# A change to a kernel

A Trainium2 kernel in raw Bass. Each change is traced through the code before it is run; then its result is given, and at the end why.

## The inputs

The reference program's inputs, by name, type and shape:

~~~text
x: float32 [16, 128, 1024]
ctx_4096: float32 [16, 128, 1024]
g_xattn: float32 [2]
g_ffn: float32 [2]
L0_ffn_base_W: float32 [1024, 1024]
L0_ffn_base_b: float32 [1024]
L0_ffn_router_W: float32 [15, 1024]
L0_ffn_router_b: float32 [15]
L0_ffn_A: float32 [8, 16, 1024]
L0_ffn_B: float32 [8, 1024, 16]
L0_ffn_expert_map: int32 [15]
L1_ffn_W: float32 [1024, 1024]
L1_ffn_b: float32 [1024]
L1_ffn_A: float32 [8, 1024, 16]
L1_ffn_B: float32 [8, 16, 1024]
L1_ffn_p_scores: float32 [8]
~~~

## The kernel

This version passes the check below. Parts that the changes do not touch are left out, as marked.

~~~python
import numpy as np
import concourse.bass as bass
from concourse import mybir
from contextlib import ExitStack
FP = mybir.dt.float32
FR = mybir.dt.float32r
ALU = mybir.AluOpType
ACT = mybir.ActivationFunctionType
AX = mybir.AxisListType
B, L, D = 16, 128, 1024
P = 128
KT = D // P
HALF = 512
E, R = 8, 16
ER = E * R
NR = 2 * E - 1
AR = ER + NR + 1
TOPK = int(2 * np.log(L))
assert TOPK == 9
LN_EPS, EPS, C_CLAMP, LORA_SCALE = 1e-5, 1e-6, 0.5, 2.0
NEG, NEG_TEST = -3.0e38, -1.0e38
(F_CYC, F_CYC_V, F_NEG, F_NEG_V, I_CORR_A, I_CORR_B, I_CYC_A, I_CYC_B, I_NEG_A, I_NEG_B,
 IDENT, N_CONST) = range(12)
def constants():
    l = np.arange(L)
    f = np.arange(L // 2)
    cyc = 2 * np.pi * np.outer(f, l) / L
    neg = 2 * np.pi * np.outer(f + 0.5, l) / L
    fc = np.concatenate([np.cos(cyc), np.sin(cyc)])
    fc[L // 2] = np.cos(np.pi * l)
    fn = np.concatenate([np.cos(neg), np.sin(neg)])
    less_last = np.eye(L)
    less_last[:, L - 1] -= 1.0
    ca = 2.0 / L * np.concatenate([np.cos(cyc), np.cos(cyc)])
    ca[0] = 1.0 / L
    ca[L // 2] = np.cos(np.pi * l) / L
    cb = 2.0 / L * np.concatenate([-np.sin(cyc), np.sin(cyc)])
    cb[0] = cb[L // 2] = 0.0
    na = 2.0 / L * np.concatenate([np.cos(neg), np.cos(neg)])
    nb = 2.0 / L * np.concatenate([-np.sin(neg), np.sin(neg)])
    fc_v = fc @ less_last
    fc_v[0, L - 1] += 2 * L
    corr_a = ca.copy()
    corr_a[0] = 0.0
    mats = [fc.T, fc_v.T, fn.T, (fn @ less_last).T, corr_a, cb, ca / 2, -cb / 2, na / 2, -nb / 2, np.eye(L)]
    return np.ascontiguousarray(np.stack(mats, axis=1), dtype=np.float32)
class Chain:
    def __init__(self, eng, sem, per):
        self.eng, self.sem, self.per = eng, sem, per
    def begin(self, b):
        self.base, self.n = b * self.per, 0
    def add(self, ins):
        self.n += 1
        ins.then_inc(self.sem, 1)
    def wait(self):
        self.eng.wait_ge(self.sem, self.base + self.n)
    def end(self):
        assert self.n == self.per, (self.n, self.per)
def exact3(nc, out, stat, mov, start, stop):
    nc.tensor.matmul(out, stat[1], mov[0], start=start, stop=False)
    nc.tensor.matmul(out, stat[0], mov[1], start=False, stop=False)
    return nc.tensor.matmul(out, stat[0], mov[0], start=False, stop=stop)
def correlation_and_routed_ffn(nc, x, ctx_in, g_x, g_f, w_t, bias, ar_t, rb, b_t, emap, consts, x2_dram):
    ctx = ExitStack()
    with ctx:
        def sb(name, shape, dt=FP):
            return ctx.enter_context(nc.sbuf_tensor(name, shape, dt))
        def pb(name, cols):
            return ctx.enter_context(nc.psum_tensor(name, [P, cols], FP))
        def sem(name):
            return ctx.enter_context(nc.semaphore(name))
        cst = sb("cst", [P, N_CONST, P])
        xs = [sb(f"x_{s}", [P, D]) for s in range(2)]
        fh, fl = sb("f_hi", [P, I_CORR_A, P], FR), sb("f_lo", [P, I_CORR_A, P], FR)
        c = sb("ctx", [P, D])
        ch, cl = sb("ctx_hi", [P, D], FR), sb("ctx_lo", [P, D], FR)
        wh, wl = sb("w_hi", [P, KT, D], FR), sb("w_lo", [P, KT, D], FR)
        arh, arl = sb("ar_hi", [P, KT, AR], FR), sb("ar_lo", [P, KT, AR], FR)
        bh, bl = sb("b_hi", [P, D], FR), sb("b_lo", [P, D], FR)
        gbias = sb("gbias", [P, D])
        rbb = sb("router_bias", [P, NR])
        mapi = sb("expert_map", [P, NR], mybir.dt.int32)
        mapf = sb("expert_map_f", [P, NR])
        onehot = sb("onehot", [P, E, NR])
        gates = sb("gates", [P, 2])
        tg = sb("tanh_gates", [P, 2])
        pows = sb("pows", [P, 1])
        ln = sb("ln", [P, D])
        qh, ql = sb("q_hi", [P, D], FR), sb("q_lo", [P, D], FR)
        kc, kcs = sb("k_cyc", [P, D]), sb("k_cyc_swapped", [P, D])
        kn, kns = sb("k_neg", [P, D]), sb("k_neg_swapped", [P, D])
        pa, pbm = sb("prod_a", [P, D]), sb("prod_b", [P, D])
        pc, pd = sb("prod_c", [P, D]), sb("prod_d", [P, D])
        c1, c2 = sb("corr_less_8", [P, D]), sb("corr_less_9", [P, D])
        ew = sb("exp_w", [P, D])
        wm = sb("w_mask", [P, D])
        wth, wtl = sb("w_time_hi", [P, D], FR), sb("w_time_lo", [P, D], FR)
        mx = sb("top8", [P, KT, 8])
        mx9 = sb("next8", [P, KT, 8])
        nmx = sb("neg_max", [P, KT])
        md = sb("top_less_max", [P, KT, TOPK])
        me = sb("top_exp", [P, KT, TOPK])
        ms = sb("top_sum", [P, KT])
        x1 = [sb(f"x1_{s}", [P, D]) for s in range(2)]
        x2 = sb("x2", [P, D])
        yh, yl = sb("ln_x1_t_hi", [P, KT, P], FR), sb("ln_x1_t_lo", [P, KT, P], FR)
        bn0, bn1 = sb("bn_x", [P, 2, 6]), sb("bn_x1", [P, 2, 6])
        mv0, mv1 = sb("mean_var_x", [P, 2]), sb("mean_var_x1", [P, 2])
        rs0, rs1 = sb("rstd_x", [P, 1]), sb("rstd_x1", [P, 1])
        lg, lg2 = sb("logits", [P, NR]), sb("logits_less_8", [P, NR])
        lm = sb("logits_top8", [P, 8])
        nlm = sb("neg_logit_max", [P, 1])
        pe_, psum_ = sb("p_exp", [P, NR]), sb("p_sum", [P, 1])
        pinv = sb("p_inv", [P, 1])
        pm = sb("p_kept", [P, NR])
        poh = sb("p_onehot", [P, E, NR])
        ewt = sb("expert_w", [P, E])
        hw = sb("h_w", [P, ER])
        hth, htl = sb("h_t_hi", [P, P], FR), sb("h_t_lo", [P, P], FR)
        ps_f = pb("ps_ffn", D)
        ps_h = pb("ps_h", HALF)
        ps_c = [pb(f"ps_c{s}", D) for s in range(2)]
        ps_t = pb("ps_t", HALF)
        consts_in, gates_in, small_in, gbias_in = sem("consts_in"), sem("gates_in"), sem("small_in"), sem("gbias_in")
        x_in, c_in = [sem("x_in0"), sem("x_in1")], sem("c_in")
        f_hi, f_lo, c_hi, c_lo = sem("f_hi"), sem("f_lo"), sem("c_hi"), sem("c_lo")
        q_hi, q_lo, wt_hi, wt_lo = sem("q_hi"), sem("q_lo"), sem("wt_hi"), sem("wt_lo")
        stage_in = [sem(f"stage_in{n}") for n in range(KT + 3)]
        stage_hi, stage_lo = sem("stage_hi"), sem("stage_lo")
        swap_c, swap_n = sem("swap_c"), sem("swap_n")
        x2_out = sem("x2_out")
        setup_dve, tanh_done, pow_ready, gb_ready = sem("setup_dve"), sem("tanh_done"), sem("pow_ready"), sem("gb_ready")
        kc_mm, kn_mm, q_mm, corr_mm, wt_mm = sem("kc_mm"), sem("kn_mm"), sem("q_mm"), sem("corr_mm"), sem("wt_mm")
        wc_mm, wn_mm, out_mm = sem("wc_mm"), sem("wn_mm"), sem("out_mm")
        yt_mm, ar_mm, main_mm, ht_mm, lora_mm = sem("yt_mm"), sem("ar_mm"), sem("main_mm"), sem("ht_mm"), sem("lora_mm")
        kc_sb, kn_sb, e_done, te_done = sem("kc_sb"), sem("kn_sb"), sem("e_done"), sem("te_done")
        yt_hi, yt_lo, pexp, ht_hi, ht_lo = sem("yt_hi"), sem("yt_lo"), sem("pexp"), sem("ht_hi"), sem("ht_lo")
        q_ready, prod_ab, mx_ready, nd_ready = sem("q_ready"), sem("prod_ab"), sem("mx_ready"), sem("nd_ready")
        corr_read, ms_ready, scaled = sem("corr_read"), sem("ms_ready"), sem("scaled")
        wc_prod, wn_prod, x1_ready, y_ready = sem("wc_prod"), sem("wn_prod"), sem("x1_ready"), sem("y_ready")
        mv0_ready, mv1_ready, rs0_ready, rs1_ready = sem("mv0_ready"), sem("mv1_ready"), sem("rs0_ready"), sem("rs1_ready")
        w_ready, x1b_ready = sem("w_ready"), sem("x1b_ready")
        lm_ready, hw_ready, x2_ready = sem("lm_ready"), sem("hw_ready"), sem("x2_ready")
        dve_x, dve_y, dve_t, dve_r = sem("dve_x"), sem("dve_y1"), sem("dve_t"), sem("dve_r")
        pool_x, pool_y = sem("pool_x"), sem("pool_y1")
        SPLITS = [(w_t[k], D, wh[:, k, :], wl[:, k, :]) for k in range(KT)]
        SPLITS += [(b_t, D, bh[:, :], bl[:, :])]
        SPLITS += [(ar_t[:, 0:KT // 2, :], KT // 2 * AR, arh[:, 0:KT // 2, :], arl[:, 0:KT // 2, :]),
                   (ar_t[:, KT // 2:KT, :], KT // 2 * AR, arh[:, KT // 2:KT, :], arl[:, KT // 2:KT, :])]
        SPLITS_AT = (3, 6, 6)
        STAGES = [ew, wm, pa, pbm, pc, pd, x1[1], x1[0], x2, ew, wm]
        def staged(n):
            cols = SPLITS[n][1]
            v = STAGES[n][:, 0:cols]
            return v if cols == D else v.rearrange("p (k a) -> p k a", a=AR)
        block = ctx.enter_context(nc.Block())
        def fixed(b, below):
            return isinstance(b, int) and b < below
        def has_next(b):
            return not (isinstance(b, int) and b == B - 1)
        def cols(h):
            return slice(h * HALF, (h + 1) * HALF)
        def blocks(h):
            return range(h * KT // 2, (h + 1) * KT // 2)
        def blk(g):
            return slice(g * P, (g + 1) * P)
        def batches(eng, first, body, last):
            first()
            with eng.Fori(0, (B - 2) // 2) as p:
                for s in (1, 2):
                    body(p * 2 + s, s % 2, p + 1)
            body(B - 1, (B - 1) % 2, B // 2)
            last()
        @block.sync
        def _(sp):
            sp.dma_start(c[:, :], ctx_in[0]).then_inc(c_in, 16)
            sp.dma_start(xs[0][:, :], x[0]).then_inc(x_in[0], 16)
            sp.dma_start(cst[:, :, :], consts).then_inc(consts_in, 16)
            sp.dma_start(gates[:, 0:1], g_x[0:1].partition_broadcast(P)).then_inc(gates_in, 16)
            sp.dma_start(gates[:, 1:2], g_f[0:1].partition_broadcast(P)).then_inc(gates_in, 16)
            sp.dma_start(rbb[:, :], rb.partition_broadcast(P)).then_inc(small_in, 16)
            sp.dma_start(mapi[:, :], emap.partition_broadcast(P)).then_inc(small_in, 16)
            def load_stages(parts):
                for n in parts:
                    if n == 9:
                        sp.wait_ge(w_ready, 2)
                    if n == 10:
                        sp.wait_ge(wt_mm, 2)
                    sp.dma_start(staged(n), SPLITS[n][0]).then_inc(stage_in[n], 16)
            load_stages(range(0, 3))
            sp.dma_start(gbias[:, :], bias.partition_broadcast(P)).then_inc(gbias_in, 16)
            def swap_cyc(b):
                sp.wait_ge(kc_sb, b + 1)
                sp.dma_start(kcs[0:P // 2, :], kc[P // 2:P, :]).then_inc(swap_c, 16)
                sp.dma_start(kcs[P // 2:P, :], kc[0:P // 2, :]).then_inc(swap_c, 16)
            def swap_neg(b):
                sp.wait_ge(kn_sb, b + 1)
                sp.dma_start(kns[0:P // 2, :], kn[P // 2:P, :]).then_inc(swap_n, 16)
                sp.dma_start(kns[P // 2:P, :], kn[0:P // 2, :]).then_inc(swap_n, 16)
            def load_ctx(b):
                sp.wait_ge(c_lo, b)
                sp.dma_start(c[:, :], ctx_in[b]).then_inc(c_in, 16)
            def load_x(b, s):
                sp.wait_ge(x1_ready, 2 * (b - 1))
                sp.dma_start(xs[s][:, :], x[b]).then_inc(x_in[s], 16)
            def store(b):
                sp.wait_ge(x2_ready, b + 1)
                sp.dma_start(x2_dram[b], x2[:, :]).then_inc(x2_out, 16)
            swap_cyc(0)
            swap_neg(0)
            load_stages(range(3, 7))
            load_ctx(1)
            sp.dma_start(xs[1][:, :], x[1]).then_inc(x_in[1], 16)
            load_stages(range(7, len(SPLITS)))
            load_ctx(2)
            swap_cyc(1)
            load_x(2, 0)
            with sp.Fori(0, (B - 4) // 2) as p:
                for s in (1, 2):
                    b = p * 2 + s
                    swap_neg(b)
                    load_ctx(b + 2)
                    store(b - 1)
                    swap_cyc(b + 1)
                    load_x(b + 2, s % 2)
            swap_neg(B - 3)
            load_ctx(B - 1)
            store(B - 4)
            swap_cyc(B - 2)
            load_x(B - 1, 1)
            swap_neg(B - 2)
            store(B - 3)
            swap_cyc(B - 1)
            swap_neg(B - 1)
            store(B - 2)
            store(B - 1)
            sp.wait_ge(x2_out, 16 * B)
        @block.gpsimd
        def _(pool):
            chx, chy = Chain(pool, pool_x, 1), Chain(pool, pool_y, 1)
            nc.gpsimd.memset(pows[:, :], -0.5).then_inc(pow_ready, 1)
            def rstd(mv, rs, made, ready, ch, b):
                ch.begin(b)
                pool.wait_ge(made, b + 1)
                pool.nop(nofuse=True)
                ch.add(nc.gpsimd.tensor_scalar(rs[:, :], mv[:, 1:2], LN_EPS, None, ALU.add))
                ch.wait()
                nc.gpsimd.tensor_tensor(rs[:, :], rs[:, :], pows[:, :], ALU.pow).then_inc(ready, 1)
                ch.end()
            def x1_bias(b, s):
                if fixed(b, 1):
                    pool.wait_ge(gb_ready, 1)
                else:
                    pool.wait_ge(x2_out, 16 * b)
                nc.gpsimd.tensor_tensor(x2[:, :], x1[s][:, :], gbias[:, :], ALU.add).then_inc(x1b_ready, 1)
            def c_low(b):
                pool.wait_ge(c_hi, b + 1)
                nc.gpsimd.tensor_tensor(cl[:, :], c[:, :], ch[:, :].bitcast(FP), ALU.subtract).then_inc(c_lo, 1)
            def q_low(b):
                pool.wait_ge(q_hi, b + 1)
                nc.gpsimd.tensor_tensor(ql[:, :], ln[:, :], qh[:, :].bitcast(FP), ALU.subtract).then_inc(q_lo, 1)
            def first():
                pool.wait_ge(pow_ready, 1)
                c_low(0)
                rstd(mv0, rs0, mv0_ready, rs0_ready, chx, 0)
                q_low(0)
                c_low(1)
                rstd(mv0, rs0, mv0_ready, rs0_ready, chx, 1)
                q_low(1)
            def ffn(b, s):
                rstd(mv1, rs1, mv1_ready, rs1_ready, chy, b)
                x1_bias(b, s)
            def body(b, s, half_next):
                ffn(b - 1, 1 - s)
                if has_next(b):
                    c_low(b + 1)
                    rstd(mv0, rs0, mv0_ready, rs0_ready, chx, b + 1)
                    q_low(b + 1)
            batches(pool, first, body, lambda: ffn(B - 1, (B - 1) % 2))
        @block.scalar
        def _(act):
            def split_weights(part):
                for n in range(*part):
                    act.wait_ge(stage_in[n], 16)
                    nc.scalar.activation(SPLITS[n][2], staged(n), ACT.Copy).then_inc(stage_hi, 1)
            def c_high(b):
                act.wait_ge(c_in, 16 * (b + 1))
                if not fixed(b, 1):
                    act.wait_ge(kn_mm, b)
                nc.scalar.activation(ch[:, :], c[:, :], ACT.Copy).then_inc(c_hi, 1)
            def q_high(b):
                act.wait_ge(q_ready, b + 1)
                if not fixed(b, 1):
                    act.wait_ge(q_mm, b)
                nc.scalar.activation(qh[:, :], ln[:, :], ACT.Copy).then_inc(q_hi, 1)
            def kc_out(b, s):
                act.wait_ge(kc_mm, b + 1)
                if not fixed(b, 1):
                    act.wait_ge(wc_prod, 2 * b)
                    act.wait_ge(swap_c, 32 * b)
                nc.scalar.activation(kc[:, :], ps_c[s][:, :], ACT.Copy).then_inc(kc_sb, 1)
            def kn_out(b):
                act.wait_ge(kn_mm, b + 1)
                if not fixed(b, 1):
                    act.wait_ge(wn_prod, 2 * b)
                    act.wait_ge(swap_n, 32 * b)
                nc.scalar.activation(kn[:, :], ps_f[:, :], ACT.Copy).then_inc(kn_sb, 1)
            def corr_exp(b, s, h):
                act.wait_ge(mx_ready, 2 * b + h + 1)
                if not fixed(b, 1):
                    act.wait_ge(w_ready, 2 * b)
                for g in blocks(h):
                    ins = nc.scalar.activation(ew[:, blk(g)], ps_c[s][:, blk(g)], ACT.Exp, bias=nmx[:, g:g + 1])
                ins.then_inc(e_done, 1)
            def top_exp(b):
                act.wait_ge(nd_ready, b + 1)
                nc.scalar.activation(me[:, :, :], md[:, :, :], ACT.Exp).then_inc(te_done, 1)
            def scale_exp(b, h):
                act.wait_ge(ms_ready, b + 1)
                act.wait_ge(e_done, 2 * b + h + 1)
                for g in blocks(h):
                    ins = nc.scalar.activation(ew[:, blk(g)], ew[:, blk(g)], ACT.Copy, scale=ms[:, g:g + 1])
                ins.then_inc(scaled, 1)
            def wt_out(b, s, h):
                act.wait_ge(wt_mm, 2 * b + h + 1)
                if not fixed(b, 1):
                    act.wait_ge(wn_mm, b)
                nc.scalar.activation(wth[:, cols(h)], ps_c[s][:, cols(h)], ACT.Copy).then_inc(wt_hi, 1)
            def yt_out(b, s, h):
                act.wait_ge(yt_mm, 2 * b + h + 1)
                if not fixed(b, 1):
                    act.wait_ge(main_mm, b)
                nc.scalar.activation(yh[:, blocks(h).start:blocks(h).stop, :],
                                     ps_c[s][:, cols(h)].rearrange("p (k t) -> p k t", t=P),
                                     ACT.Copy).then_inc(yt_hi, 1)
            def router_exp(b):
                act.wait_ge(lm_ready, b + 1)
                nc.scalar.activation(pe_[:, :], lg[:, :], ACT.Exp, bias=nlm[:, 0:1],
                                     accum_out=psum_[:, 0:1]).then_inc(pexp, 1)
            def ht_out(b):
                act.wait_ge(ht_mm, b + 1)
                if not fixed(b, 1):
                    act.wait_ge(lora_mm, b)
                nc.scalar.activation(hth[:, :], ps_t[:, 0:P], ACT.Copy).then_inc(ht_hi, 1)
            def first():
# ... lines 346 to 350 left out
                nc.scalar.activation(tg[:, :], gates[:, :], ACT.Tanh).then_inc(tanh_done, 1)
                split_weights((0, 1))
                kc_out(0, 0)
                split_weights((1, SPLITS_AT[0]))
                kn_out(0)
                split_weights((SPLITS_AT[0], SPLITS_AT[1]))
                corr_exp(0, 0, 0)
                corr_exp(0, 0, 1)
# ... lines 359 to 364 left out
                q_high(1)
                split_weights((SPLITS_AT[1], len(SPLITS)))
                kc_out(1, 1)
            def body(b, s, half_next):
                yt_out(b - 1, 1 - s, 0)
                yt_out(b - 1, 1 - s, 1)
                corr_exp(b, s, 0)
                kn_out(b)
                corr_exp(b, s, 1)
                if has_next(b):
                    c_high(b + 1)
                router_exp(b - 1)
                top_exp(b)
                scale_exp(b, 0)
                scale_exp(b, 1)
                wt_out(b, s, 0)
                wt_out(b, s, 1)
                ht_out(b - 1)
                if has_next(b):
                    q_high(b + 1)
                    kc_out(b + 1, 1 - s)
            def last():
                yt_out(B - 1, (B - 1) % 2, 0)
                yt_out(B - 1, (B - 1) % 2, 1)
                router_exp(B - 1)
                ht_out(B - 1)
            batches(act, first, body, last)
        @block.vector
        def _(dve):
            chx, chy = Chain(dve, dve_x, 2), Chain(dve, dve_y, 2)
            cht, chr_ = Chain(dve, dve_t, 9), Chain(dve, dve_r, 8)
            def setup():
                n = [0]
                def step(ins):
                    n[0] += 1
                    ins.then_inc(setup_dve, 1)
# ... lines 401 to 409 left out
                dve.wait_ge(setup_dve, n[0])
            def split_weights(part):
                for n in range(*part):
                    dve.wait_ge(stage_hi, n + 1)
                    nc.vector.tensor_tensor(SPLITS[n][3], staged(n), SPLITS[n][2].bitcast(FP),
                                            ALU.subtract).then_inc(stage_lo, 1)
            def half_stats(src, bn, h, ch):
                ch.add(nc.vector.bn_stats(bn[:, h, :], src[:, cols(h)]))
            def stats(bn, mv, ready, ch):
                ch.wait()
                dve.nop(nofuse=True)
                nc.vector.bn_aggr(mv[:, :], bn[:, :, :]).then_inc(ready, 1)
                ch.end()
            def x_half_stats(b, s, half, h):
                if h == 0:
                    chx.begin(b)
                    dve.wait_ge(x_in[s], 16 * (half + 1))
                half_stats(xs[s], bn0, h, chx)
                if h == 1:
                    stats(bn0, mv0, mv0_ready, chx)
            def ln_x(b, s):
                dve.wait_ge(rs0_ready, b + 1)
                if not fixed(b, 2):
                    dve.wait_ge(yt_mm, 2 * (b - 1))
                nc.vector.tensor_scalar(ln[:, :], xs[s][:, :], mv0[:, 0:1], rs0[:, 0:1],
                                        ALU.subtract, ALU.mult).then_inc(q_ready, 1)
            def x1_half(b, s, h):
                dve.wait_ge(out_mm, 2 * b + h + 1)
                if not fixed(b, 2):
                    dve.wait_ge(x1b_ready, b - 1)
                nc.vector.scalar_tensor_tensor(x1[s][:, cols(h)], ps_c[s][:, cols(h)], tg[:, 0:1], xs[s][:, cols(h)],
                                               ALU.mult, ALU.add).then_inc(x1_ready, 1)
            def x1_half_stats(b, s, h):
                if h == 0:
                    chy.begin(b)
                dve.wait_ge(x1_ready, 2 * b + h + 1)
                half_stats(x1[s], bn1, h, chy)
                if h == 1:
                    stats(bn1, mv1, mv1_ready, chy)
            def ln_x1(b, s):
                dve.wait_ge(rs1_ready, b + 1)
                dve.wait_ge(q_lo, b + 2 if has_next(b) else B)
                nc.vector.tensor_scalar(ln[:, :], x1[s][:, :], mv1[:, 0:1], rs1[:, 0:1],
                                        ALU.subtract, ALU.mult).then_inc(y_ready, 1)
            def yt_low(b, s, h):
                dve.wait_ge(yt_hi, 2 * b + h + 1)
                part = slice(blocks(h).start, blocks(h).stop)
                nc.vector.tensor_tensor(yl[:, part, :], ps_c[s][:, cols(h)].rearrange("p (k t) -> p k t", t=P),
                                        yh[:, part, :].bitcast(FP), ALU.subtract).then_inc(yt_lo, 1)
            def products(b, s):
                dve.wait_ge(q_mm, b + 1)
                dve.wait_ge(kc_sb, b + 1)
                if not fixed(b, 1):
                    dve.wait_ge(w_ready, 2 * b)
                for h in range(2):
                    nc.vector.tensor_tensor(c1[:, cols(h)], ps_c[s][:, cols(h)], kc[:, cols(h)],
                                            ALU.mult).then_inc(prod_ab, 1)
                    if h == 0:
                        dve.wait_ge(swap_c, 32 * (b + 1))
                    nc.vector.tensor_tensor(c2[:, cols(h)], ps_c[s][:, cols(h)], kcs[:, cols(h)],
                                            ALU.mult).then_inc(prod_ab, 1)
            def top_8(b, s, h):
                dve.wait_ge(corr_mm, 2 * b + h + 1)
                dve.nop(nofuse=True)
                for g in blocks(h):
                    ins = nc.vector.max(mx[:, g, :], ps_c[s][:, blk(g)])
                cht.add(ins)
                cht.wait()
                nc.vector.tensor_scalar(nmx[:, blocks(h).start:blocks(h).stop],
                                        mx[:, blocks(h).start:blocks(h).stop, 0], -1.0, None,
                                        ALU.mult).then_inc(mx_ready, 1)
            def less_8(b, s, h):
                dve.wait_ge(e_done, 2 * b + h + 1)
                dve.nop(nofuse=True)
                for g in blocks(h):
                    ins = nc.vector.match_replace(c1[:, blk(g)], mx[:, g, :], ps_c[s][:, blk(g)], NEG)
                ins.then_inc(corr_read, 1)
            def ninth(b, h):
                dve.wait_ge(corr_read, 2 * b + h + 1)
                dve.nop(nofuse=True)
                for g in blocks(h):
                    ins = nc.vector.max(mx9[:, g, :], c1[:, blk(g)])
                cht.add(ins)
            def top_differences(b):
                cht.wait()
                cht.add(nc.vector.memset(mx9[:, :, 1:8], NEG))
                cht.add(nc.vector.tensor_tensor(md[:, :, 0:8], mx[:, :, :],
                                                mx[:, :, 0:1].to_broadcast([P, KT, 8]), ALU.subtract))
                nc.vector.tensor_tensor(md[:, :, 8:9], mx9[:, :, 0:1], mx[:, :, 0:1],
                                        ALU.subtract).then_inc(nd_ready, 1)
            def less_9(h):
                if h == 0:
                    cht.wait()
                    dve.nop(nofuse=True)
                for g in blocks(h):
                    ins = nc.vector.match_replace(c2[:, blk(g)], mx9[:, g, :], c1[:, blk(g)], NEG)
                cht.add(ins)
            def top_sums(b):
                dve.wait_ge(te_done, b + 1)
                cht.add(nc.vector.tensor_reduce(ms[:, :], me[:, :, :], AX.X, ALU.add))
            def inverse_sums(b):
                cht.wait()
                nc.vector.reciprocal(ms[:, :], ms[:, :]).then_inc(ms_ready, 1)
            def weights(b, h):
                cht.wait()
                dve.wait_ge(scaled, 2 * b + h + 1)
                if not fixed(b, 1):
                    dve.wait_ge(wt_mm, 2 * b)
                nc.vector.scalar_tensor_tensor(wm[:, cols(h)], c2[:, cols(h)], NEG_TEST, ew[:, cols(h)],
                                               ALU.is_lt, ALU.mult).then_inc(w_ready, 1)
            def wt_low(b, s, h):
                dve.wait_ge(wt_hi, 2 * b + h + 1)
                nc.vector.tensor_tensor(wtl[:, cols(h)], ps_c[s][:, cols(h)], wth[:, cols(h)].bitcast(FP),
                                        ALU.subtract).then_inc(wt_lo, 1)
            def conv_cyc(b, s):
                dve.wait_ge(wc_mm, b + 1)
                if not fixed(b, 1):
                    dve.wait_ge(out_mm, 2 * b)
                nc.vector.tensor_tensor(pa[:, :], ps_c[s][:, :], kc[:, :], ALU.mult).then_inc(wc_prod, 1)
                nc.vector.tensor_tensor(pbm[:, :], ps_c[s][:, :], kcs[:, :], ALU.mult).then_inc(wc_prod, 1)
            def conv_neg(b, s):
                dve.wait_ge(wn_mm, b + 1)
                dve.wait_ge(kn_sb, b + 1)
                nc.vector.tensor_tensor(pc[:, :], ps_c[1 - s][:, :], kn[:, :], ALU.mult).then_inc(wn_prod, 1)
                dve.wait_ge(swap_n, 32 * (b + 1))
                nc.vector.tensor_tensor(pd[:, :], ps_c[1 - s][:, :], kns[:, :], ALU.mult).then_inc(wn_prod, 1)
            def logits(b):
                chr_.begin(b)
                dve.wait_ge(ar_mm, b + 1)
                chr_.add(nc.vector.tensor_tensor(lg[:, :], ps_h[:, ER:ER + NR], rbb[:, :], ALU.add))
            def top_logits():
                chr_.wait()
                dve.nop(nofuse=True)
                chr_.add(nc.vector.max(lm[:, :], lg[:, :]))
            def mark_logits():
                chr_.wait()
                nc.vector.tensor_scalar(nlm[:, :], lm[:, 0:1], -1.0, None, ALU.mult).then_inc(lm_ready, 1)
                chr_.add(nc.vector.match_replace(lg2[:, :], lm[:, :], lg[:, :], NEG))
            def inverse_exp_sum(b):
                dve.wait_ge(pexp, b + 1)
                chr_.add(nc.vector.reciprocal(pinv[:, :], psum_[:, :]))
            def keep_probs():
                chr_.wait()
                chr_.add(nc.vector.tensor_scalar(pm[:, :], lg2[:, :], NEG_TEST, pinv[:, 0:1], ALU.is_lt, ALU.mult))
            def kept_probs():
                chr_.wait()
                chr_.add(nc.vector.tensor_tensor(pm[:, :], pm[:, :], pe_[:, :], ALU.mult))
            def probs_of_experts():
                chr_.wait()
                chr_.add(nc.vector.tensor_tensor(poh[:, :, :], onehot[:, :, :],
                                                 pm[:, :].unsqueeze(1).to_broadcast([P, E, NR]), ALU.mult))
            def expert_weights():
                chr_.wait()
                chr_.add(nc.vector.tensor_reduce(ewt[:, :], poh[:, :, :], AX.X, ALU.add))
            def weigh_h(b):
                chr_.wait()
                chr_.end()
                if not fixed(b, 1):
                    dve.wait_ge(ht_mm, b)
                nc.vector.tensor_tensor(hw[:, :].rearrange("p (e r) -> p e r", r=R),
                                        ps_h[:, 0:ER].rearrange("p (e r) -> p e r", r=R),
                                        ewt[:, :].unsqueeze(2).to_broadcast([P, E, R]),
                                        ALU.mult).then_inc(hw_ready, 1)
            def ht_low(b):
                dve.wait_ge(ht_hi, b + 1)
                nc.vector.tensor_tensor(htl[:, :], ps_t[:, 0:P], hth[:, :].bitcast(FP),
                                        ALU.subtract).then_inc(ht_lo, 1)
            def x2_step(b):
                dve.wait_ge(lora_mm, b + 1)
                dve.wait_ge(x1b_ready, b + 1)
                nc.vector.scalar_tensor_tensor(x2[:, :], ps_f[:, :], tg[:, 1:2], x2[:, :],
                                               ALU.mult, ALU.add).then_inc(x2_ready, 1)
            def x1_and_products(b, s):
                x1_half(b, s, 0)
                x1_half_stats(b, s, 0)
                if has_next(b):
                    products(b + 1, 1 - s)
                x1_half(b, s, 1)
                x1_half_stats(b, s, 1)
            def first():
                x_half_stats(0, 0, 0, 0)
                x_half_stats(0, 0, 0, 1)
                ln_x(0, 0)
                dve.wait_ge(f_hi, 1)
                nc.vector.tensor_tensor(fl[:, :, :], cst[:, 0:I_CORR_A, :], fh[:, :, :].bitcast(FP),
                                        ALU.subtract).then_inc(f_lo, 1)
                setup()
                split_weights((0, SPLITS_AT[0]))
                products(0, 0)
                split_weights((SPLITS_AT[0], SPLITS_AT[1]))
                cht.begin(0)
                for h in range(2):
                    top_8(0, 0, h)
                for h in range(2):
                    less_8(0, 0, h)
                for h in range(2):
                    ninth(0, h)
                top_differences(0)
                less_9(0)
                top_sums(0)
                inverse_sums(0)
                less_9(1)
                for h in range(2):
                    weights(0, h)
                cht.end()
                for h in range(2):
                    wt_low(0, 0, h)
                    x_half_stats(1, 1, 0, h)
                ln_x(1, 1)
                split_weights((SPLITS_AT[1], SPLITS_AT[2]))
                dve.wait_ge(stage_lo, SPLITS_AT[2])
                conv_cyc(0, 0)
                conv_neg(0, 0)
                split_weights((SPLITS_AT[2], len(SPLITS)))
                dve.wait_ge(stage_lo, len(SPLITS))
                x1_and_products(0, 0)
            def body(b, s, half_next):
                ln_x1(b - 1, 1 - s)
                cht.begin(b)
                top_8(b, s, 0)
                yt_low(b - 1, 1 - s, 0)
                yt_low(b - 1, 1 - s, 1)
                top_8(b, s, 1)
                less_8(b, s, 0)
                less_8(b, s, 1)
                ninth(b, 0)
                logits(b - 1)
                ninth(b, 1)
                top_logits()
                top_differences(b)
                mark_logits()
                less_9(0)
                top_sums(b)
                inverse_exp_sum(b - 1)
                inverse_sums(b)
                less_9(1)
                keep_probs()
                kept_probs()
                weights(b, 0)
                probs_of_experts()
                weights(b, 1)
                cht.end()
                expert_weights()
                weigh_h(b - 1)
                for h in range(2):
                    wt_low(b, s, h)
                    if has_next(b):
                        x_half_stats(b + 1, 1 - s, half_next, h)
                ht_low(b - 1)
                if has_next(b):
                    ln_x(b + 1, 1 - s)
                conv_cyc(b, s)
                conv_neg(b, s)
                x2_step(b - 1)
                x1_and_products(b, s)
            def last():
                ln_x1(B - 1, (B - 1) % 2)
                for h in range(2):
                    yt_low(B - 1, (B - 1) % 2, h)
                logits(B - 1)
                top_logits()
                mark_logits()
                inverse_exp_sum(B - 1)
                keep_probs()
                kept_probs()
                probs_of_experts()
                expert_weights()
                weigh_h(B - 1)
                ht_low(B - 1)
                x2_step(B - 1)
            batches(dve, first, body, last)
        @block.tensor
        def _(pe):
            def transform(out, mat, hi, lo, done):
                for h in range(2):
                    ins = exact3(nc, out[:, cols(h)], (fh[:, mat, :], fl[:, mat, :]), (hi[:, cols(h)], lo[:, cols(h)]),
                                 True, True)
                ins.then_inc(done, 1)
            def k_cyc(b, s):
                pe.wait_ge(c_lo, b + 1)
                if not fixed(b, 1):
                    pe.wait_ge(wn_prod, 2 * b)
                transform(ps_c[s], F_CYC_V, ch, cl, kc_mm)
            def k_neg(b):
                if not fixed(b, 2):
                    pe.wait_ge(x2_ready, b - 1)
                transform(ps_f, F_NEG_V, ch, cl, kn_mm)
            def q_cyc(b, s):
                pe.wait_ge(q_lo, b + 1)
                pe.wait_ge(kc_sb, b + 1)
                transform(ps_c[s], F_CYC, qh, ql, q_mm)
            def correlate(b, s):
                for h in range(2):
                    pe.wait_ge(prod_ab, 4 * b + 2 * (h + 1))
                    for g in blocks(h):
                        nc.tensor.matmul(ps_c[s][:, blk(g)], c1[:, blk(g)], cst[:, I_CORR_A, :],
                                         start=True, stop=False)
                        ins = nc.tensor.matmul(ps_c[s][:, blk(g)], c2[:, blk(g)], cst[:, I_CORR_B, :],
                                               start=False, stop=True)
                    ins.then_inc(corr_mm, 1)
            def weights_back(b, s, h):
                pe.wait_ge(w_ready, 2 * b + h + 1)
                for g in blocks(h):
                    ins = nc.tensor.transpose(ps_c[s][:, blk(g)], wm[:, blk(g)], cst[:, IDENT, :])
                ins.then_inc(wt_mm, 1)
            def transform_weights(b, s):
                pe.wait_ge(wt_lo, 2 * (b + 1))
                transform(ps_c[s], F_CYC, wth, wtl, wc_mm)
                if not fixed(b, 1):
                    pe.wait_ge(yt_lo, 2 * b)
                transform(ps_c[1 - s], F_NEG, wth, wtl, wn_mm)
            def out_cyc(b, s, h):
                pe.wait_ge(wc_prod, 2 * (b + 1))
                nc.tensor.matmul(ps_c[s][:, cols(h)], cst[:, I_CYC_A, :], pa[:, cols(h)], start=True, stop=False)
                nc.tensor.matmul(ps_c[s][:, cols(h)], cst[:, I_CYC_B, :], pbm[:, cols(h)], start=False, stop=False)
            def out_neg(b, s, h):
                pe.wait_ge(wn_prod, 2 * (b + 1))
                nc.tensor.matmul(ps_c[s][:, cols(h)], cst[:, I_NEG_A, :], pc[:, cols(h)], start=False, stop=False)
                ins = nc.tensor.matmul(ps_c[s][:, cols(h)], cst[:, I_NEG_B, :], pd[:, cols(h)],
                                       start=False, stop=True)
                ins.then_inc(out_mm, 1)
            def out_and_next(b, s):
                out_cyc(b, s, 0)
                if has_next(b):
                    k_cyc(b + 1, 1 - s)
                out_cyc(b, s, 1)
                out_neg(b, s, 0)
                if has_next(b):
                    q_cyc(b + 1, 1 - s)
                out_neg(b, s, 1)
            def transpose_y(b, s):
                pe.wait_ge(y_ready, b + 1)
                for h in range(2):
                    for g in blocks(h):
                        ins = nc.tensor.transpose(ps_c[s][:, blk(g)], ln[:, blk(g)], cst[:, IDENT, :])
                    ins.then_inc(yt_mm, 1)
            def a_and_router(b):
                pe.wait_ge(stage_lo, len(SPLITS))
                if not fixed(b, 1):
                    pe.wait_ge(hw_ready, b)
                for k in range(KT):
                    if k % (KT // 2) == 0:
                        pe.wait_ge(yt_lo, 2 * b + k // (KT // 2) + 1)
                    ins = exact3(nc, ps_h[:, 0:AR], (yh[:, k, :], yl[:, k, :]), (arh[:, k, :], arl[:, k, :]),
                                 k == 0, k == KT - 1)
                ins.then_inc(ar_mm, 1)
            def ffn_main(b, ks):
                if ks[0] == 0:
                    if has_next(b):
                        pe.wait_ge(kn_sb, b + 2)
                    else:
                        pe.wait_ge(x2_ready, b)
                for k in ks:
                    for h in range(2):
                        ins = exact3(nc, ps_f[:, cols(h)], (yh[:, k, :], yl[:, k, :]),
                                     (wh[:, k, cols(h)], wl[:, k, cols(h)]), k == 0, False)
                if ks[-1] == KT - 1:
                    ins.then_inc(main_mm, 1)
            def transpose_h(b):
                pe.wait_ge(hw_ready, b + 1)
                if not fixed(b, 1):
                    pe.wait_ge(ht_lo, b)
                nc.tensor.transpose(ps_t[:, 0:P], hw[:, :], cst[:, IDENT, :]).then_inc(ht_mm, 1)
            def lora(b):
                pe.wait_ge(ht_lo, b + 1)
                for h in range(2):
                    ins = exact3(nc, ps_f[:, cols(h)], (hth[:, :], htl[:, :]), (bh[:, cols(h)], bl[:, cols(h)]),
                                 False, True)
                ins.then_inc(lora_mm, 1)
            def first():
                pe.wait_ge(consts_in, 16)
                pe.wait_ge(f_lo, 1)
                k_cyc(0, 0)
                k_neg(0)
                q_cyc(0, 0)
                correlate(0, 0)
                weights_back(0, 0, 0)
                weights_back(0, 0, 1)
                transform_weights(0, 0)
                out_and_next(0, 0)
            def body(b, s, half_next):
                correlate(b, s)
                transpose_y(b - 1, 1 - s)
                k_neg(b)
                a_and_router(b - 1)
                ffn_main(b - 1, range(0, 5))
                weights_back(b, s, 0)
                ffn_main(b - 1, range(5, 6))
                weights_back(b, s, 1)
                transpose_h(b - 1)
                ffn_main(b - 1, range(6, 7))
                transform_weights(b, s)
                ffn_main(b - 1, range(7, 8))
                lora(b - 1)
                out_and_next(b, s)
            def last():
                transpose_y(B - 1, (B - 1) % 2)
                a_and_router(B - 1)
                ffn_main(B - 1, range(KT))
                transpose_h(B - 1)
                lora(B - 1)
            batches(pe, first, body, last)
def attention_and_clamped_ffn(nc, ctx_in, ctx_t, g_x, g_f, w_t, bias, a_t, b_t, pscores, consts, x2_dram, out):
    ctx = ExitStack()
    with ctx:
        def sb(name, shape, dt=FP):
            return ctx.enter_context(nc.sbuf_tensor(name, shape, dt))
        def pb(name, cols):
            return ctx.enter_context(nc.psum_tensor(name, [P, cols], FP))
        def sem(name):
            return ctx.enter_context(nc.semaphore(name))
        TILES = D // P
        GT = 2
        GROUPS = TILES // GT
        GC = GT * P
# ... lines 825 to 864 left out
        stage_in = [sem("stage2_in0"), sem("stage2_in1")]
        stage_hi, stage_lo = sem("stage2_hi"), sem("stage2_lo")
        tanh_done, pow_ready, out_done = sem("tanh2_done"), sem("pow2_ready"), sem("out_done")
        mv2_r, mv3_r, rs2_r, rs3_r = sem("mv2_r"), sem("mv3_r"), sem("rs2_r"), sem("rs3_r")
# ... lines 869 to 881 left out
        SPLITS = [(w_t[k], wh[:, k, :], wl[:, k, :]) for k in range(KT)]
        SPLITS += [(b_t, bh[:, :], bl[:, :]), (a_t, ah[:, :, :].rearrange("p k a -> p (k a)"),
                                               al[:, :, :].rearrange("p k a -> p (k a)"))]
        block = ctx.enter_context(nc.Block())
        def fixed(b, below):
            return isinstance(b, int) and b < below
        def cols(h):
            return slice(h * HALF, (h + 1) * HALF)
        def all_batches(eng, batch):
            batch(0, 0, 0, False, False, True)
            batch(1, 1, 1, True, False, True)
            with eng.Fori(0, (B - 4) // 2) as p:
                for s in (0, 1):
                    batch(p * 2 + (s + 2), s, p + (s + 1), True, True, True)
            batch(B - 2, 0, (B - 1) // 2, True, True, True)
            batch(B - 1, 1, B // 2, True, True, False)
        @block.sync
        def _(sp):
# ... lines 900 to 905 left out
            for n in range(2):
                sp.dma_start(stage[n][:, :], SPLITS[n][0]).then_inc(stage_in[n], 16)
            sp.dma_start(zbias[:, :], bias.partition_broadcast(P)).then_inc(small_in, 16)
            sp.dma_start(pcol[:, :], pscores).then_inc(small_in, 16)
            def load_ctx_t(b):
                sp.wait_ge(c_lo, b + 1)
                sp.dma_start(c[:, :].rearrange("p (k c) -> p k c", c=P), ctx_t[b]).then_inc(ct_in, 16)
            def load_ctx(b):
                sp.wait_ge(v_lo, 2 * b)
                sp.dma_start(c[:, :], ctx_in[b]).then_inc(c_in, 16)
            def load_x2(b, s):
                sp.wait_ge(x3_r, GROUPS * (b - 1))
                sp.dma_start(x2[s][:, :], x2_dram[b]).then_inc(x2_in[s], 16)
            def store(b):
                sp.wait_ge(out_r, b + 1)
                sp.dma_start(out[b], z[:, :]).then_inc(out_done, 16)
            load_ctx_t(0)
            for n in range(2, len(SPLITS)):
                if n == 3:
                    load_ctx(1)
                if n == 6:
                    load_ctx_t(1)
                sp.wait_ge(stage_hi, n - 1)
                sp.wait_ge(stage_lo, n - 1)
                sp.dma_start(stage[n % 2][:, :], SPLITS[n][0]).then_inc(stage_in[n % 2], 16)
            def batch(b, s, half_next, ffn, fin, more):
                if ffn and more:
                    load_x2(b + 1, 1 - s)
                    load_ctx(b + 1)
                if ffn and more:
                    load_ctx_t(b + 1)
                if fin:
                    store(b - 2)
# ... lines 939 to 956 left out
            def q_low(b, s):
                pool.wait_ge(q_hi, b + 1)
                nc.gpsimd.tensor_tensor(ql[s][:, :], q[:, :], qh[s][:, :].bitcast(FP), ALU.subtract).then_inc(q_lo, 1)
            def c_low(b, s):
                pool.wait_ge(c_hi, b + 1)
                nc.gpsimd.tensor_tensor(cl[s][:, :], c[:, :], ch[s][:, :].bitcast(FP),
                                        ALU.subtract).then_inc(c_lo, 1)
            def v_low(b, h):
                pool.wait_ge(v_hi, 2 * b + h + 1)
                nc.gpsimd.tensor_tensor(vl[:, 4 * h:4 * h + 4, :], c[:, cols(h)].rearrange("p (k c) -> p k c", c=P),
                                        vh[:, 4 * h:4 * h + 4, :].bitcast(FP), ALU.subtract).then_inc(v_lo, 1)
            def normalise(b, n):
                pool.wait_ge(inv_r, TILES * b + n + 1)
                pool.nop(nofuse=True)
                nc.gpsimd.tensor_scalar(pr[n % 2][:, :], pr[n % 2][:, :], rinv[:, n:n + 1], tg[:, 0:1],
                                        ALU.mult, ALU.mult).then_inc(prob_r, 1)
# ... lines 973 to 1013 left out
        def _(act):
            def q_high(b, s):
                act.wait_ge(q_r, b + 1)
                if not fixed(b, 2):
                    act.wait_ge(s_mm, TILES * (b - 1))
                nc.scalar.activation(qh[s][:, :], q[:, :], ACT.Copy).then_inc(q_hi, 1)
            def c_high(b, s):
                act.wait_ge(c_in, 16 * (b + 1))
                if not fixed(b, 2):
                    act.wait_ge(s_mm, TILES * (b - 1))
                nc.scalar.activation(ch[s][:, :], c[:, :], ACT.Copy).then_inc(c_hi, 1)
# ... lines 1025 to 1033 left out
            def exps(b, n):
                act.wait_ge(max_r, TILES * b + n + 1)
                if not (fixed(b, 1) and n < 2):
                    act.wait_ge(t_mm, 2 * TILES * b + 2 * (n - 1))
                nc.scalar.activation(pr[n % 2][:, :], ps_s[n % 2][:, :], ACT.Exp, bias=nmx[:, n:n + 1],
                                     accum_out=rsum[:, n:n + 1]).then_inc(exp_r, 1)
# ... lines 1040 to 1056 left out
            def u_high(b):
                act.wait_ge(ut_mm, b + 1)
                if fixed(b, 1):
                    act.wait_ge(small_in, 32)
                if not fixed(b, 1):
                    act.wait_ge(m_mm, 2 * b)
                nc.scalar.activation(uth[:, :], ps_f[:, 0:P], ACT.Copy, scale=pcol[:, 0:1]).then_inc(ut_hi, 1)
# ... lines 1064 to 1072 left out
            def z_squares(b, h):
                act.wait_ge(z_r, 2 * b + h + 1)
                nc.scalar.activation(ps_f[:, :], z[:, cols(h)], ACT.Square,
                                     accum_out=nrm[:, 2 * h:2 * h + 1]).then_inc(sq_z, 1)
            def split(n):
                act.wait_ge(stage_in[n % 2], 16 * (n // 2 + 1))
                nc.scalar.activation(SPLITS[n][1], stage[n % 2][:, :], ACT.Copy).then_inc(stage_hi, 1)
            def batch(b, s, half_next, ffn, fin, more):
                for n in range(TILES):
# ... lines 1082 to 1104 left out
                    if not ffn:
                        for m in range(n, n + 1 if n < TILES - 1 else len(SPLITS)):
                            split(m)
            c_high(0, 0)
# ... lines 1109 to 1123 left out
        def _(dve):
            chq, chy, chg = Chain(dve, dve_q, 2), Chain(dve, dve_y, 2), Chain(dve, dve_g, 4)
            def stats(src, mv, ready, ch):
                for h in range(2):
                    ch.add(nc.vector.bn_stats(bn[:, h, :], src[:, cols(h)]))
                ch.wait()
                dve.nop(nofuse=True)
                nc.vector.bn_aggr(mv[:, :], bn[:, :, :]).then_inc(ready, 1)
            def x2_stats(b, s, half):
                chq.begin(b)
                dve.wait_ge(x2_in[s], 16 * (half + 1))
                stats(x2[s], mv2, mv2_r, chq)
                chq.end()
            def ln_x2(b, s):
                dve.wait_ge(rs2_r, b + 1)
                if not fixed(b, 2):
                    dve.wait_ge(yt_mm, 2 * (b - 1))
                nc.vector.tensor_scalar(q[:, :], x2[s][:, :], mv2[:, 0:1], rs2[:, 0:1],
                                        ALU.subtract, ALU.mult).then_inc(q_r, 1)
            def x3_stats(b, s):
                chy.begin(b)
                dve.wait_ge(x3_r, GROUPS * (b + 1))
                stats(x3[s], mv3, mv3_r, chy)
                chy.end()
            def ln_x3(b, s, last):
                dve.wait_ge(rs3_r, b + 1)
                dve.wait_ge(q_lo, b + 1 if last else b + 2)
                nc.vector.tensor_scalar(q[:, :], x3[s][:, :], mv3[:, 0:1], rs3[:, 0:1],
                                        ALU.subtract, ALU.mult).then_inc(y_r, 1)
            def row_max(b, n):
                dve.wait_ge(s_mm, TILES * b + n + 1)
                if not fixed(b, 1):
                    dve.wait_ge(exp_r, TILES * (b - 1) + n + 1)
                nc.vector.tensor_reduce(nmx[:, n:n + 1], ps_s[n % 2][:, :], AX.X, ALU.max,
                                        negate=True).then_inc(max_r, 1)
            def inverse_sum(b, n):
                dve.wait_ge(exp_r, TILES * b + n + 1)
                if not fixed(b, 1):
                    dve.wait_ge(prob_r, TILES * (b - 1) + n + 1)
                nc.vector.reciprocal(rinv[:, n:n + 1], rsum[:, n:n + 1]).then_inc(inv_r, 1)
            def tile_low(b, n):
                g = n // GT
                for h in range(2):
                    dve.wait_ge(t_hi, 2 * (TILES * b + n) + h + 1)
                    part = (slice(None), slice(4 * h, 4 * h + 4), slice((n % GT) * P, (n % GT + 1) * P))
                    nc.vector.tensor_tensor(ptl[g % 2][part], ps_t[h][:, :].rearrange("p (k t) -> p k t", t=P),
                                            pth[g % 2][part].bitcast(FP), ALU.subtract).then_inc(t_lo, 1)
            def residual(b, s, g):
                dve.wait_ge(av_mm, GROUPS * b + g + 1)
                if g in (0, 2) and not fixed(b, 2):
                    dve.wait_ge(xz_r, 2 * (b - 1) - 1 + g // 2)
                part = slice(g * GC, (g + 1) * GC)
                nc.vector.tensor_tensor(x3[s][:, part], ps_o[:, 0:GC], x2[s][:, part], ALU.add).then_inc(x3_r, 1)
            def y_low(b):
                for h in range(2):
                    dve.wait_ge(yt_hi, 2 * b + h + 1)
                    nc.vector.tensor_tensor(yl[:, 4 * h:4 * h + 4, :],
                                            ps_t[h][:, :].rearrange("p (k t) -> p k t", t=P),
                                            yh[:, 4 * h:4 * h + 4, :].bitcast(FP), ALU.subtract).then_inc(yt_lo, 1)
            def add_bias(b, h):
                dve.wait_ge(z_mm, 2 * b + h + 1)
                if fixed(b, 1):
                    dve.wait_ge(small_in, 32)
                if not fixed(b, 1) and h == 0:
                    dve.wait_ge(out_done, 16 * b)
                nc.vector.tensor_tensor(z[:, cols(h)], ps_f[:, :], zbias[:, cols(h)], ALU.add).then_inc(z_r, 1)
            def u_low(b):
                dve.wait_ge(ut_hi, b + 1)
                nc.vector.scalar_tensor_tensor(utl[:, :], ps_f[:, 0:P], pcol[:, 0:1], uth[:, :].bitcast(FP),
                                               ALU.mult, ALU.subtract).then_inc(ut_lo, 1)
            def add_x3(b, s, h):
                dve.wait_ge(sq_z, 2 * b + h + 1)
                nc.vector.scalar_tensor_tensor(z[:, cols(h)], z[:, cols(h)], tg[:, 1:2], x3[s][:, cols(h)],
                                               ALU.mult, ALU.add).then_inc(xz_r, 1)
# ... lines 1198 to 1212 left out
            def split(n):
                dve.wait_ge(stage_hi, n + 1)
                nc.vector.tensor_tensor(SPLITS[n][2], stage[n % 2][:, :], SPLITS[n][1].bitcast(FP),
                                        ALU.subtract).then_inc(stage_lo, 1)
            def batch(b, s, half_next, ffn, fin, more):
                for n in range(TILES):
# ... lines 1219 to 1259 left out
                    if not ffn:
                        for m in range(n, n + 1 if n < TILES - 1 else len(SPLITS)):
                            split(m)
            x2_stats(0, 0, 0)
# ... lines 1264 to 1288 left out
        def _(pe):
# ... lines 1290 to 1333 left out
            def u_product(b):
                pe.wait_ge(yt_lo, 2 * (b + 1))
                pe.wait_ge(stage_lo, len(SPLITS))
                if not fixed(b, 1):
                    pe.wait_ge(sq_z, 2 * b)
# ... lines 1339 to 1342 left out
            def m_product(b, h):
                if h == 0:
                    pe.wait_ge(ut_lo, b + 1)
                else:
                    pe.wait_ge(sq_m, 2 * b + 1)
                exact3(nc, ps_f[:, :], (uth[:, :], utl[:, :]), (bh[:, cols(h)], bl[:, cols(h)]),
                       True, True).then_inc(m_mm, 1)
# ... lines 1350 to 1399 left out
def build(nc, t):
    x2_dram = nc.dram_tensor("x2_dram", [B, L, D], FP, kind="Internal").ap()
# ... lines 1402 to 1408 left out
def kernel(x, ctx_4096, g_xattn, g_ffn, L0_ffn_base_W, L0_ffn_base_b, L0_ffn_router_W, L0_ffn_router_b, L0_ffn_A,
# ... lines 1410 to 1427 left out
    for name, a in lay.items():
        a = np.ascontiguousarray(a)
        arrays[f"in_{name}"] = a
        t[name] = nc.dram_tensor(f"in_{name}", a.shape, mybir.dt.from_np(a.dtype), kind="ExternalInput").ap()
    t["out"] = nc.dram_tensor("out_0", (B, L, D), FP, kind="ExternalOutput").ap()
# ... lines 1433 to 1436 left out
~~~

## The check

Each version is built for the chip and then run in the instruction-level simulator with its race detector on. The run must end, and the outputs must be finite and agree with the reference within bounds. A version can fail by a data race, a semaphore race, a deadlock, NaN or inf, wrong values, a read of memory that it has not written, or a refusal by the build. The simulator fills memory that was never written with NaN and refuses most reads of bytes that still belong to an earlier tile. The race detector takes semaphore waits and drains, with what follows from them, as order. Queue order serves between TensorE's matmuls and transposes, except in the row-tile case below; on another engine it does not order a compute instruction's write after an earlier compute instruction's read, whatever the distance. It also counts as data races, when nothing orders them, two engines on one PSUM bank and 32-partition quadrant, reads included; two matmuls from different row tiles of one tiling mode into one bank and quadrant; and two Pool instructions in which different Q7 cores both read or both write the same 16 partitions, the cores being counted from each operand's start partition. A wait on an engine's compute instruction covers its earlier compute instructions. Most reads of SBUF or PSUM bytes last written under another tensor's name are refused, padding included.

## Change 1, to the kernel above

~~~diff
--- before.py
+++ after.py
@@ -147,7 +147,7 @@
         SPLITS += [(b_t, D, bh[:, :], bl[:, :])]
         SPLITS += [(ar_t[:, 0:KT // 2, :], KT // 2 * AR, arh[:, 0:KT // 2, :], arl[:, 0:KT // 2, :]),
                    (ar_t[:, KT // 2:KT, :], KT // 2 * AR, arh[:, KT // 2:KT, :], arl[:, KT // 2:KT, :])]
-        SPLITS_AT = (3, 6, 6)
+        SPLITS_AT = (4, 6, 6)
         STAGES = [ew, wm, pa, pbm, pc, pd, x1[1], x1[0], x2, ew, wm]
         def staged(n):
             cols = SPLITS[n][1]
~~~

### Trace

1. The single hunk changes `SPLITS_AT = (3, 6, 6)` to `(4, 6, 6)`. It is read in `first()` on ScalarE and in `first()` on VectorE. It touches the position of split n = 3: `stage_in[3]`, `stage_hi`, `stage_lo`, staging buffer `STAGES[3]` = `pbm`, and destinations `wh[:, 3, :]` and `wl[:, 3, :]`. The sync queue uses literals (`range(0, 3)`, `range(3, 7)`) and does not read the constant.

2. ScalarE queue in `first()`, from the printed lines. Before: `split_weights((0, 1))`, `kc_out(0, 0)`, splits 1 and 2, `kn_out(0)`, splits 3, 4, 5, then `corr_exp`. After: split 0, `kc_out(0, 0)`, splits 1, 2, 3, `kn_out(0)`, splits 4, 5, `corr_exp(0, 0, 0)`. Split 3 now precedes `kn_out(0)`. Its wait is `act.wait_ge(stage_in[n], 16)` with n = 3.

3. VectorE queue: `split_weights((0, 4))` now runs before `products(0, 0)`, then splits 4 and 5. Each one waits `stage_hi >= n + 1`, so split 3 waits for `stage_hi` = 4. The third range, (6, 6), is still empty, and the last is (6, 11). The total is 4 + 2 + 0 + 5 = 11 splits in order, so counts such as `dve.wait_ge(stage_lo, SPLITS_AT[2])` still mean 6.

4. Question: who raises `stage_in[3]`? Only `sp.dma_start(staged(n), SPLITS[n][0]).then_inc(stage_in[n], 16)` inside `load_stages`. The first call covers n = 0, 1, 2. Stage 3 belongs to `load_stages(range(3, 7))`.

5. What stands before that call on the sync queue: `load_stages(range(0, 3))`, the `gbias` DMA, `swap_cyc(0)`, `swap_neg(0)`, then `load_stages(range(3, 7))`. `swap_cyc(0)` waits `kc_sb >= 1`. `kc_out(0, 0)` on ScalarE increments it ahead of splits 1 to 3, so this wait can be met once TensorE gives `kc_mm` = 1. `swap_neg(0)` waits `kn_sb >= 1`.

6. Who raises `kn_sb`? Only `nc.scalar.activation(kn[:, :], ps_f[:, :], ACT.Copy).then_inc(kn_sb, 1)` in `kn_out`. Its first call is `kn_out(0)`, which now sits behind split 3 on ScalarE.

7. The chain therefore closes. ScalarE at split 3 waits for `stage_in[3]` = 16. That DMA is behind the sync engine's wait for `kn_sb` = 1, and that increment is behind ScalarE's split 3. A semaphore wait holds the issuing sequencer, and the Trainium skill (DMA: Bandwidth & Descriptors) says a semaphore wait for a DMA happens on its issuing sequencer before dispatch, so the sync engine cannot send the stage 3 load early.

8. Can another path open it? `stage_in[3]` is a semaphore of its own, made by `[sem(f"stage_in{n}") for n in range(KT + 3)]`, so loads 0 to 2 do not reach it. `kn_sb` has no other incrementer in the printed code. The omitted ScalarE lines 346 to 350 precede the tanh, and 359 to 364 follow `corr_exp(0, 0, 1)`; neither range lies between splits and `kn_out(0)`. No DMA from another queue for `staged(3)` is printed.

9. Values at the stop. Splits 0, 1, 2 finish: `stage_hi` = 3, `kc_sb` = 1, `swap_c` = 32, `stage_in[3]` = 0, `kn_sb` = 0. VectorE finishes three low splits and waits on `stage_hi` = 4. TensorE can complete `k_cyc(0, 0)`, `k_neg(0)` and `q_cyc(0, 0)`, since `q_lo` = 1 and `kc_sb` = 1. Then `correlate(0, 0)` waits `prod_ab >= 2`, which `products(0, 0)` behind VectorE's split 3 never gives. Pool can reach its wait for the batch 1 context, whose load is also behind `swap_neg(0)`.

10. Does some race come first? Work before the stop keeps its earlier order: splits 0 to 2 read `ew`, `wm`, `pa`, after their own `stage_in` waits, and their low halves follow `stage_hi`. Split 3 never executes, so `pbm` gets no new access. PSUM accesses up to there are unchanged: `kc_out` reads `ps_c[0]` after `kc_mm`, and `q_cyc` overwrites it after `kc_sb`. Nothing new is exposed.

11. In the old order, ScalarE reached `kn_out(0)` after needing only stages 0 to 2, which matches the sync split at 3. The new bound of 4 asks for one stage more than is loaded before `swap_neg(0)`.

12. Weighing: the cycle between ScalarE and the sync queue holds on every schedule and at the first batch, and no earlier data fault was found. The forecast is that the run hangs, with outputs never written.

Verdict before the run: it deadlocks (chance of passing: 2 in 100).

### Result

The version deadlocked.

~~~text
DeadlockException: Deadlock detected!
simulate(): machine quiescent with 54 timeline(s) still parked — deadlock:
  core 0 I-1298: parked on SemWait { wait: SyncWait { sync_type: semaphore, id: 158, ant_name: Some("prod_ab"), wait_mode: sem_ge_imm, wait_value: Some(2), wait_reg: None }, receive_overhead_ns: 29 }
  core 0 I-192: parked on SemWait { wait: SyncWait { sync_type: semaphore, id: 109, ant_name: Some("c_hi"), wait_mode: sem_ge_imm, wait_value: Some(2), wait_reg: None }, receive_overhead_ns: 35 }
  core 0 I-286: parked on SemWait { wait: SyncWait { sync_type: semaphore, id: 118, ant_name: Some("stage_in3"), wait_mode: sem_ge_imm, wait_value: Some(16), wait_reg: None }, receive_overhead_ns: 8 }
[cut]
~~~

## Trying a fix

Step 7 found this cycle. In the message, I-286 is ScalarE's `stage_in3` wait for 16, I-1298 TensorE's `prod_ab` wait for 2, I-192 Pool's `c_hi` wait for 2; the sync queue's `kn_sb` wait is cut. Stage 3 must load before `swap_neg(0)`, so both load ranges should follow `SPLITS_AT[0]`.

~~~diff
--- before.py
+++ after.py
@@ -188,5 +188,5 @@
                         sp.wait_ge(wt_mm, 2)
                     sp.dma_start(staged(n), SPLITS[n][0]).then_inc(stage_in[n], 16)
-            load_stages(range(0, 3))
+            load_stages(range(0, SPLITS_AT[0]))
             sp.dma_start(gbias[:, :], bias.partition_broadcast(P)).then_inc(gbias_in, 16)
             def swap_cyc(b):
@@ -209,5 +209,5 @@
             swap_cyc(0)
             swap_neg(0)
-            load_stages(range(3, 7))
+            load_stages(range(SPLITS_AT[0], 7))
             load_ctx(1)
             sp.dma_start(xs[1][:, :], x[1]).then_inc(x_in[1], 16)
~~~

The load of stage 3 is now issued before the sync queue waits on `kc_sb` or `kn_sb`, so ScalarE can finish split 3 and reach `kn_out(0)`. Its target `pbm` has no earlier use, and `conv_cyc(0, 0)` overwrites it only after `stage_lo` reaches 6. Every stage is still loaded once and the split counts stay 11. The remaining risk is an order in the lines left out, which looks small. Chance of passing: 96 in 100.

The patched version passed the check.

The run confirms that the first batch now gets past split 3 and that every later wait, race test and value bound holds; the patched version was not run on a chip. The patch cures the fault: stage 3's load no longer stands behind `kn_sb`, and split 3 keeps its new place. It gives up the old order on the sync queue, where stage 3 came after the `gbias` load and both swaps. No wait was added or removed.

## Why change 1 failed

What decides the case is that a queue's wait holds everything behind it. The code shows this, and the Trainium skill's DMA page says that a DMA's semaphore wait is held on its issuing sequencer. Before the change, ScalarE needed only stages 0 to 2 ahead of `kn_out(0)`, exactly the stage loads that the sync queue issued before `swap_neg(0)`. A chip would hang too, because the cycle is in the program's own waits (not run).

The trace in hindsight. The forecast was right. Steps 5 to 7 decided it, and they hold. Step 9 rests partly on left-out lines: the calls that bring `q_hi` and `c_hi` to 1 are not printed. The message settles that doubt for TensorE, which is parked at `prod_ab` >= 2, so `q_cyc(0, 0)` was passed. It also confirms Pool's stop at `c_hi` >= 2. The rest of step 9, such as `stage_hi` = 3, agrees with the code, but the printed part of the message does not show it.

To carry over. When a constant moves staged work ahead of another step on one engine, find the load that feeds each moved item and check that no wait ahead of that load needs the step just pushed back, above all where the loading queue uses its own literals for the same split.
